# A change to a kernel

A Trainium2 kernel in raw Bass. Each change is traced through the code before it is run; then its result is given, and at the end why.

## The inputs

From the reference program:

~~~python
kernel_name = 'mk_sandwich_d1_jaxref_r8_8b87e7'
~~~

The reference program's inputs, by name, type and shape:

~~~text
L0_attn_hidden_states: float32 [2, 512, 512]
L0_attn_Wq_a: float32 [512, 192]
L0_attn_q_a_ln_w: float32 [192]
L0_attn_Wq_b: float32 [192, 6144]
L0_attn_Wkv_a: float32 [512, 128]
L0_attn_kv_a_ln_w: float32 [64]
L0_attn_Wkv_b: float32 [64, 8192]
L0_attn_Wo: float32 [4096, 512]
L0_ffn_w1q: float32 [1376, 128]
L0_ffn_a1: float32 [2, 512]
L0_ffn_b1: float32 [1376, 2]
L0_ffn_w3q: float32 [1376, 128]
L0_ffn_a3: float32 [2, 512]
L0_ffn_b3: float32 [1376, 2]
L0_ffn_w2q: float32 [512, 344]
L0_ffn_a2: float32 [2, 1376]
L0_ffn_b2: float32 [512, 2]
~~~

## The kernel

This version passes the check below. Parts that the changes do not touch are left out, as marked.

~~~python
import concourse.bass as bass
from concourse import mybir
import numpy as np
F32 = mybir.dt.float32
F32R = mybir.dt.float32r
ALU = mybir.AluOpType
ACT = mybir.ActivationFunctionType
AX = mybir.AxisListType
P = 128
BATCH, SEQ, D = 2, 512, 512
TOK = BATCH * SEQ
TB = TOK // P
QB = SEQ // P
DC = D // P
H, PAIRS = 32, 16
# ... lines 16 to 19 left out
SCALE = float(NOPE + ROPE) ** -0.5
# ... lines 21 to 25 left out
UNITS = 2 * QB
PU = BATCH * UNITS
HID, RANK = 1376, 2
# ... lines 29 to 33 left out
SV_COLS = 2 * RKV + 2 * D
# ... lines 35 to 38 left out
class Map:
    def __init__(self, nc, start, end):
        self.nc, self.at, self.end = nc, start, end
    def take(self, name, shape, dt=F32):
        t = self.nc.alloc_sbuf_tensor_at(name, shape, dt, offset=self.at)
        self.at += (4 * int(np.prod(shape[1:])) + 31) // 32 * 32
        assert self.at <= self.end, (name, self.at, self.end)
        return t
def build(nc, x_d, wa_d, lnw_d, cst_d, kcs_d, sq_d, sv_d, w13_d, bs_d, a13_d, a2_d, w2_d, b2_d, out_d):
    wvo_d = nc.dram_tensor("wvo_scratch", [PAIRS, P, D], F32, kind="Internal").ap()
    top = nc.sbuf_usable_end // 32 * 32
    start = (nc.sbuf_base + 63) // 64 * 64
    keep = Map(nc, start, top)
    ident = keep.take("ident", [P, P])
    keep_eps = keep.take("eps", [P, 8])
    cst = keep.take("cst", [P, 3 * SEQ + 8])
    ot = keep.take("ot", [P, TB, PAIRS, P])
    late = keep.at
# ... lines 57 to 61 left out
    att = Map(nc, late, top)
# ... lines 63 to 79 left out
    rb = att.take("rb", [P, QB, 2, RKV])
    rsb = att.take("rsb", [P, SEQ])
    vs = att.take("vs", [P, D])
    att.at += 32
    pt = att.take("pt", [P, 2, 2, QB, SEQ])
# ... lines 85 to 87 left out
    fir = Map(nc, start + 4 * P + 32 + CST_BYTES, late)
    xa = fir.take("xa", [P, TB, D])
    xn = fir.take("xn", [P, TB, D])
    xt_hi = fir.take("xt_hi", [P, 4, DC, P], F32R)
    xt_lo = fir.take("xt_lo", [P, 4, DC, P], F32R)
    qn = fir.take("qn", [P, TB, 2 * P])
    fi2 = Map(nc, att.at, top)
    wa = fi2.take("wa", [P, DC, LAT])
    wa_hi = fi2.take("wa_hi", [P, DC, LAT], F32R)
    wa_lo = fi2.take("wa_lo", [P, DC, LAT], F32R)
    lnw = fi2.take("lnw", [P, RQ + RKV])
    kcs = fi2.take("kcs", [P, QB, 2, ROPE])
    kra = fi2.take("kra", [P, TB, ROPE])
    krb = fi2.take("krb", [P, TB, ROPE])
    sqj = fi2.take("sqj", [P, 2, RQ])
    st1 = fi2.take("st1", [P, TB, 16])
    pro = Map(nc, late, top - 4 * 2 * PAIRS * D)
    wv_raw = pro.take("wv_raw", [P, 3, 2, D])
    o_s = pro.take("o_s", [P, 2, 2, PAIRS // 2, P], F32R)
# ... lines 107 to 119 stand in the diff
    w13_hi = ffn.take("w13_hi", [P, 2, HID], F32R)
    w13_lo = ffn.take("w13_lo", [P, 2, HID], F32R)
    bs_s = ffn.take("bs_s", [96, HID], F32R)
    xf_hi = ffn.take("xf_hi", [P, TOK], F32R)
    xf_lo = ffn.take("xf_lo", [P, TOK], F32R)
    b2 = ffn.take("b2", [P, D])
    a2 = ffn.take("a2", [P, RT, FOLD, 32])
    b2_s = ffn.take("b2_s", [P, D], F32R)
    l2 = ffn.take("l2", [P, 2, SEQ], F32R)
    sg = ffn.take("sg", [P, 2, SEQ])
    ff2 = Map(nc, top - 4 * 2 * PAIRS * D, top)
# ... lines 131 to 133 left out
    fs_lo = ff2.take("fs_lo", [P, 2, RT, SEQ], F32R)
    ff3 = Map(nc, late, late + 28 * 1024)
    wd = ff3.take("wd", [P, RT, D])
    wd_hi = ff3.take("wd_hi", [P, RT, D], F32R)
    wd_lo = ff3.take("wd_lo", [P, RT, D], F32R)
    z2 = ff3.take("z2", [P, 2, D])
# ... lines 140 to 147 stand in the diff
        return t % 2 if t else 6
    def sems(phase, words):
        return Semaphores((n, nc.alloc_semaphore(f"{phase}_{n}")) for n in words.split())
    f = sems("first", """eps_set table_set stats_made_raw ident_zero ident_made wa_in lnw_in cst_in kcs_in stats_made std_made rstd_made xn_made
        x_turned xt_hi_made xt_split wa_hi_made wa_split lat_made squares_summed std_rms_made rstd_rms_made
        qn_made krot_parts kvn_made qk_turned qk_hi_made qk_split""")
    x_in = [nc.alloc_semaphore(f"x_in{t}") for t in range(TB)]
    a = sems("attention", """sq_in sv_in wq_made wq_hi_made wq_split q_made q_rotated pe_added qt_hi_made qt_split
# ... lines 156 to 162 stand in the diff
        out_sent0 out_sent1""")
    xb = x_d.rearrange("b (t p) d -> (b t) p d", p=P)
    ob = out_d.rearrange("b (t p) d -> (b t) p d", p=P)
    block = nc.Block()
    with block:
        @block.sync
        def _(sp):
            sp.dma_start(xa[:, 0, :], xb[0]).then_inc(x_in[0], 16)
            sp.dma_start(wa[:, :, :], wa_d).then_inc(f.wa_in, 16)
            for t in range(1, 4):
                sp.dma_start(xa[:, t, :], xb[t]).then_inc(x_in[t], 16)
            sp.dma_start(lnw[:, :], lnw_d).then_inc(f.lnw_in, 16)
            sp.dma_start(kcs[:, :, :, :], kcs_d).then_inc(f.kcs_in, 16)
            sp.dma_start(sq[:, :], sq_d[0]).then_inc(a.sq_in, 16)
            for t in range(4, TB):
                sp.dma_start(xa[:, t, :], xb[t]).then_inc(x_in[t], 16)
            sp.dma_start(cst[:, :], cst_d).then_inc(f.cst_in, 16)
            sp.dma_start(sv[:, :], sv_d[0]).then_inc(a.sv_in, 16)
            with nc.sync.Fori(0, PAIRS - 1) as p:
                sp.wait_ge(a.wq_split, p + 1)
                sp.dma_start(sq[:, :], sq_d[bass.ds(p + 1, 1)].rearrange("a p n -> p (a n)")).then_inc(a.sq_in, 16)
                sp.wait_ge(a.wvo_made, p + 1)
                sp.dma_start(sv[:, :], sv_d[bass.ds(p + 1, 1)].rearrange("a p n -> p (a n)")).then_inc(a.sv_in, 16)
                sp.wait_ge(a.wvo_moved, p + 1)
                sp.dma_start(wvo_d[bass.ds(p, 1)].rearrange("a p n -> p (a n)"), vs[:, :]).then_inc(a.wvo_out, 16)
            sp.wait_ge(a.q_made, 4 * PAIRS)
            for k in range(PAIRS // 2):
                if k == 4:
                    sp.wait_ge(a.wvo_moved, PAIRS)
                    sp.dma_start(wvo_d[PAIRS - 1], vs[:, :]).then_inc(a.wvo_out, 16)
                if k >= 3:
                    sp.wait_ge(c.wv_split, 2 * (k - 2))
                if k == PAIRS // 2 - 1:
                    sp.wait_ge(a.wvo_out, 16 * PAIRS)
                sp.dma_start(wv_raw[:, k % 3, :, :], wvo_d[2 * k:2 * k + 2].rearrange("a p n -> p a n"))\
# ... lines 198 to 210 stand in the diff
            for sent in (g.out_sent0, g.out_sent1):
                sp.wait_ge(sent, 16 * (TB // 2))
        @block.gpsimd
        def _(pool):
            nc.gpsimd.memset(ident[:, :], 0.0).then_inc(f.ident_zero, 1)
            pool.wait_ge(f.ident_zero, 1)
            nc.gpsimd.affine_select(out=ident[:, :], in_=ident[:, :], compare_op=ALU.not_equal, fill=1.0,
                                    base=0, pattern=[[-1, P]], channel_multiplier=1).then_inc(f.ident_made, 1)
            for k in range(DC):
                pool.wait_ge(f.wa_hi_made, k + 1)
                nc.gpsimd.tensor_tensor(wa_lo[:, k, :], wa[:, k, :], wa_hi[:, k, :].bitcast(F32), ALU.subtract)\
                  .then_inc(f.wa_split, 1)
            def add_rotated(gi, h, spread_before=None):
# ... lines 224 to 226 left out
                nc.gpsimd.tensor_tensor(qrot[RKV:P, h, :], qrot[RKV:P, h, :], qswp[RKV:P, h, :], ALU.add)\
                  .then_inc(a.pe_added, 1)
            def spread(m, added, first=False):
# ... lines 230 to 234 left out
                nc.gpsimd.tensor_copy(rb[:, :, :, :],
                                      rinv.rearrange("p (h i) -> p i h", h=2).unsqueeze(3).to_broadcast([P, QB, 2, RKV]))\
# ... lines 237 to 243 left out
                        add_rotated(4 * p + 4 + h, h, 2 * p + 1 if h == 0 else None)
                spread(2 * p + 1, 4 * p + (4 if last else 6))
            for h in range(2):
                add_rotated(h, h)
            body(0, first=True)
# ... lines 249 to 254 stand in the diff
                    for k in range(1, FOLD):
                        pool.wait_ge(g.gu_made, 12 * hf + 4 * r + k + 1)
                        if (hf, r, k) != (0, 0, 1):
                            pool.wait_ge(g.fold_added, 3 * (3 * hf + r) + k - 1)
                        at = lambda q: (12 * hf + 4 * r + q) % 8
                        nc.gpsimd.tensor_tensor(fs[0:n, hf, r, :], gu[0:n, at(0), :] if k == 1 else fs[0:n, hf, r, :],
                                                gu[0:n, at(k), :], ALU.add).then_inc(g.fold_added, 1)
        @block.scalar
        def _(act):
            def lat_view(t):
                return bank[2 + t % 2]
            def weights_hi(w, first=False):
# ... lines 267 to 271 left out
                nc.scalar.activation(w1_hi[:, :, 0:RKV], pv[:, 0], ACT.Copy)
                nc.scalar.activation(w1_hi[:, :, RKV:P], rv[:, 0], ACT.Copy)
                nc.scalar.activation(w2[:, :, 0:RKV], pv[:, 1], ACT.Copy)
                nc.scalar.activation(w2[:, :, RKV:P], rv[:, 1], ACT.Copy).then_inc(a.wq_hi_made, 1)
            def query_hi(gi, b, h, s_done=None):
# ... lines 277 to 279 left out
                nc.scalar.activation(qt_hi[:, b, h, :], qrot[:, h, :], ACT.Copy).then_inc(a.qt_hi_made, 1)
            def exponent(U, k, s_first=False, old=None):
                n = P * (k % QB + 1)
# ... lines 283 to 287 left out
                nc.scalar.activation(pr[:, k % 4, 0:n], ss[:, k % 2, 0:n], ACT.Exp, bias=negmax[:, k % 8:k % 8 + 1],
                                     scale=-1.0, accum_out=rsum[:, k:k + 1]).then_inc(a.exp_made, 1)
            def move_p(U, k, old=None):
                i, h, b = k % QB, k // QB % 2, k // UNITS
# ... lines 292 to 294 left out
                nc.scalar.activation(pt[:, b, h, 0:i + 1, i * P:(i + 1) * P],
                                     bank[2 + k % 2][:, 0:(i + 1) * P].rearrange("p (j q) -> p j q", q=P),
                                     ACT.Copy).then_inc(a.p_moved, 1)
            def move_r(m, first=False):
# ... lines 299 to 301 left out
                nc.scalar.activation(rsb[:, :], bank[XB][:, :], ACT.Copy).then_inc(a.r_moved, 1)
            def split_weights(q):
                act.wait_ge((c.wv_in0, c.wv_in1, c.wv_in2)[q // 2 % 3], 16 * (q // 6 + 1))
                nc.scalar.activation(wv[:, slot(q), 0, :], wv_raw[:, q // 2 % 3, q % 2, :], ACT.Copy)\
                  .then_inc(c.wv_hi_made, 1)
            def split_output(t, hh):
                if t:
                    act.wait_ge(c.o_used, 2 * t + hh - 1)
                if hh:
                    act.wait_ge(a.o_scaled, 2 * PAIRS - (1 if t < QB else 0))
# ... lines 312 to 318 stand in the diff
                                     scale=cst[0:96, 3 * SEQ + 1:3 * SEQ + 2]).then_inc(c.lp_hi_made, 1)
            def second_deviation(u):
                act.wait_ge(c.dve_step, 7 * u + 7)
# ... lines 322 to 330 stand in the diff
                    if last and k == 6:
                        split_output(0, 0)
                    if last and k in (13, 14):
                        if k == 13:
                            act.wait_ge(a.o_made, 2 * PAIRS - 1)
# ... lines 336 to 344 left out
                    if k in (2, 4):
                        h = (k - 2) // 2
                        query_hi(4 * p + 2 + h, 1, h, None if first else PU * (p - 1) + UNITS + QB * (h + 1))
                    if k in (10, 12) and not last:
                        h = (k - 10) // 2
                        query_hi(4 * p + 4 + h, 0, h, PU * p + QB * (h + 1))
# ... lines 351 to 354 left out
                    if k == 9:
# ... lines 356 to 358 left out
                        nc.scalar.activation(vs[:, :], bank[XB][:, :], ACT.Copy).then_inc(a.wvo_moved, 1)
# ... lines 360 to 365 left out
            for t in range(TB + 4):
                if 0 <= t - 3 < TB:
                    u = t - 3
                    act.wait_ge(f.lat_made, u + 1)
                    nc.scalar.activation(sqj[:, 0, :], lat_view(u)[:, 0:RQ], ACT.Square, scale=RQ ** -0.5,
                                         accum_out=st1[:, u, 10:11]).then_inc(f.squares_summed, 1)
                    nc.scalar.activation(sqj[:, 1, 0:RKV], lat_view(u)[:, RQ:RQ + RKV], ACT.Square, scale=RKV ** -0.5,
                                         accum_out=st1[:, u, 11:12]).then_inc(f.squares_summed, 1)
# ... lines 374 to 376 left out
                if 0 <= t - 1 < TB:
# ... lines 378 to 381 left out
                    nc.scalar.activation(xt_hi[:, u % 4, :, :], bank[u % 2][:, :].rearrange("p (c n) -> p c n", c=DC),
                                         ACT.Copy).then_inc(f.xt_hi_made, 1)
                if 0 <= t - 4 < TB:
# ... lines 385 to 387 left out
                    nc.scalar.activation(ql_hi[:, :, u * P:(u + 1) * P],
                                         tq[:, 0:2 * P].rearrange("p (c n) -> p c n", c=2), ACT.Copy)
                    nc.scalar.activation(kt_hi[:, u * P:(u + 1) * P], tq[:, 2 * P:3 * P], ACT.Copy)\
                      .then_inc(f.qk_hi_made, 1)
                if t == 0:
                    act.wait_ge(f.wa_in, 16)
                    for k in range(DC):
                        nc.scalar.activation(wa_hi[:, k, :], wa[:, k, :], ACT.Copy).then_inc(f.wa_hi_made, 1)
# ... lines 396 to 411 left out
            split_output(0, 1)
            move_r(2 * PAIRS - 1)
            for q in range(10, PAIRS):
                if q == 10:
                    act.wait_ge(a.o_made, 2 * PAIRS)
                if q == 14:
                    act.wait_ge(a.o_scaled, 2 * PAIRS)
                split_weights(q)
# ... lines 420 to 453 stand in the diff
                act.wait_ge(g.fold_added, 3 * (3 * hf + r + 1))
                nc.scalar.activation(fs_hi[0:n, hf, r, :], fs[0:n, hf, r, :], ACT.Copy).then_inc(g.fs_hi_made, 1)
            def lora_down_hi(hf):
                act.wait_ge(g.la_made, RT * (hf + 1))
                nc.scalar.activation(l2[:, hf, :], bank[3][:, :], ACT.Copy, scale=LORA_SCALE).then_inc(g.l2_hi_made, 1)
            for hf in range(2):
                for n in range(12):
                    G, rows = 12 * hf + n, RROWS[n // FOLD]
                    act.wait_ge(g.gate_made, G + 1)
                    if G >= 2:
                        act.wait_ge(g.gu_made, G - 1)
                    nc.scalar.activation(sg[0:rows, G % 2, :], bank[5 + G % 2][0:rows, :], ACT.Silu)\
# ... lines 466 to 476 stand in the diff
                        nc.scalar.activation(wd_hi[:, :, :], wd[:, :, :], ACT.Copy).then_inc(g.wd_hi_made, 1)
                    if n in (7, 11):
                        down_hi(hf, n // FOLD - 1)
                    if G == 13:
                        down_hi(0, RT - 1)
                    if G == 14:
                        lora_down_hi(0)
                    if G == 7:
                        act.wait_ge(g.b2_in, 16)
                        nc.scalar.activation(b2_s[:, :], b2[:, :], ACT.Copy).then_inc(g.b2_hi_made, 1)
            down_hi(1, RT - 1)
            lora_down_hi(1)
            for t in range(TB):
# ... lines 490 to 493 left out
                nc.scalar.activation(z2[:, t % 2, :], bank[YB[t % 3]][:, :], ACT.Identity, scale=st3[:, t % 2, 9:10],
                                     bias=st3[:, t % 2, 10:11]).then_inc(g.z_made, 1)
        @block.vector
        def _(dve):
            def weights_lo(w):
# ... lines 499 to 501 left out
                for cols, src in ((slice(0, RKV), pv), (slice(RKV, P), rv)):
                    nc.vector.tensor_tensor(w1_lo[:, :, cols], src[:, 0], w1_hi[:, :, cols].bitcast(F32), ALU.subtract)
                    last = nc.vector.tensor_tensor(w2[64:P, :, cols], src[64:P, 1], w2[64:P, :, cols].bitcast(F32),
                                                   ALU.subtract)
                last.then_inc(a.wq_split, 1)
            def rotate_swapped(gi, h, first=False):
# ... lines 508 to 511 left out
                nc.vector.tensor_tensor(qswp[64:96, h, :], G[96:128, :], sin1[96:128, :], ALU.mult)
                nc.vector.tensor_tensor(qswp[96:128, h, :], G[64:96, :], sin1[64:96, :], ALU.mult)
            def rotate_own(gi, h, first=False):
                if not first:
                    dve.wait_ge(a.qt_split, gi - 1)
                nc.vector.tensor_tensor(qrot[:, h, :], bank[6 + h][:, :], cos1, ALU.mult).then_inc(a.q_rotated, 1)
            def query_lo(gi, b, h):
                dve.wait_ge(a.qt_hi_made, gi + 1)
                nc.vector.tensor_tensor(qt_lo[:, b, h, :], qrot[:, h, :], qt_hi[:, b, h, :].bitcast(F32), ALU.subtract)\
                  .then_inc(a.qt_split, 1)
            def mask_and_max(U, k, first=False):
                n = P * (k % QB + 1)
# ... lines 524 to 527 left out
                nc.vector.tensor_tensor_reduce(out=ss[:, k % 2, 0:n], in0=bank[k % 2][:, 0:n], in1=mask[:, SEQ - n:SEQ],
                                               scale=-SCALE, scalar=3.4e38, op0=ALU.add, op1=ALU.min,
                                               accum_out=negmax[:, k % 8:k % 8 + 1]).then_inc(a.s_masked, 1)
# ... lines 531 to 535 left out
            def scale_o(m, p, b):
                dve.wait_ge(a.r_moved, m + 1)
                dve.wait_ge(a.o_made, m + 1)
                nc.vector.tensor_tensor(ot[:, b * QB:(b + 1) * QB, bass.ds(p, 1), :].rearrange("p t a n -> p t (a n)"),
                                        bank[4][:, :].rearrange("p (t n) -> p t n", t=QB),
                                        rsb[:, :].rearrange("p (t n) -> p t n", t=QB), ALU.mult).then_inc(a.o_scaled, 1)
            def split_weights(q):
# ... lines 543 to 549 left out
                nc.vector.tensor_tensor(wv[:, slot(q), 1, :], raw, wv[:, slot(q), 0, :].bitcast(F32), ALU.subtract)\
                  .then_inc(c.wv_split, 1)
            def split_output(t, hh):
                dve.wait_ge(c.o_hi_made, 2 * t + hh + 1)
                nc.vector.tensor_tensor(o_s[:, hh, 1, :, :], ot[:, t, 8 * hh:8 * hh + 8, :],
                                        o_s[:, hh, 0, :, :].bitcast(F32), ALU.subtract).then_inc(c.o_split, 1)
            def lora_lo(u):
                dve.wait_ge(c.lp_hi_made, u + 1)
                for k, l in enumerate((lg, lu)):
                    last = nc.vector.scalar_tensor_tensor(l[64:96, u * P:(u + 1) * P], bank[4][64:96, 0:P],
                                                          cst[64:96, 3 * SEQ + k:3 * SEQ + k + 1],
                                                          l[64:96, u * P:(u + 1) * P].bitcast(F32),
                                                          ALU.mult, ALU.subtract)
                last.then_inc(c.lp_split, 1)
            def body(p, first=False, last=False):
                for k in range(PU):
# ... lines 566 to 568 left out
                    if last and k == 7:
                        split_output(0, 0)
# ... lines 571 to 605 left out
            def normalise(t):
# ... lines 607 to 609 left out
                nc.vector.tensor_scalar(xn[:, t, :], xa[:, t, :], st1[:, t, 6:7], st1[:, t, 9:10],
                                        ALU.subtract, ALU.mult).then_inc(f.xn_made, 1)
            moments(0)
            for t in range(TB + 4):
                if 0 <= t - 2 < TB:
                    u = t - 2
                    dve.wait_ge(f.xt_hi_made, u + 1)
                    nc.vector.tensor_tensor(xt_lo[:, u % 4, :, :], bank[u % 2][:, :].rearrange("p (c n) -> p c n", c=DC),
                                            xt_hi[:, u % 4, :, :].bitcast(F32), ALU.subtract).then_inc(f.xt_split, 1)
                if 0 <= t - 3 < TB:
                    u = t - 3
                    lat, q = bank[2 + u % 2], u % QB
# ... lines 622 to 626 left out
                    nc.vector.tensor_tensor(kra[:, u, :], lat[:, RQ + RKV:LAT], kcs[:, q, 0, :], ALU.mult)\
                      .then_inc(f.krot_parts, 1)
                    nc.vector.tensor_tensor(krb[:, u, 0:HR], lat[:, LAT - HR:LAT], kcs[:, q, 1, 0:HR], ALU.mult)\
                      .then_inc(f.krot_parts, 1)
                    nc.vector.tensor_tensor(krb[:, u, HR:ROPE], lat[:, RQ + RKV:LAT - HR], kcs[:, q, 1, HR:ROPE],
                                            ALU.mult).then_inc(f.krot_parts, 1)
                    dve.wait_ge(f.rstd_rms_made, u + 1)
                    rq, rc = st1[:, u, 14:15], st1[:, u, 15:16]
                    nc.vector.scalar_tensor_tensor(qn[:, u, 0:RQ], lat[:, 0:RQ], rq, lnw[:, 0:RQ], ALU.mult, ALU.mult)
                    nc.vector.scalar_tensor_tensor(qn[:, u, RQ:2 * P], lat[:, P:RQ], rq, lnw[:, P:RQ], ALU.mult, ALU.mult)\
                      .then_inc(f.qn_made, 1)
                    nc.vector.scalar_tensor_tensor(kvn[:, u, 0:RKV], lat[:, RQ:RQ + RKV], rc, lnw[:, RQ:RQ + RKV],
                                                   ALU.mult, ALU.mult)
                    dve.wait_ge(f.krot_parts, 3 * (u + 1))
                    nc.vector.tensor_tensor(kvn[:, u, RKV:P], kra[:, u, :], krb[:, u, :], ALU.add).then_inc(f.kvn_made, 1)
# ... lines 642 to 647 left out
                if 0 <= t - 4 < TB:
# ... lines 649 to 651 left out
                    nc.vector.tensor_tensor(ql_lo[:, :, u * P:(u + 1) * P],
                                            tq[:, 0:2 * P].rearrange("p (c n) -> p c n", c=2),
                                            ql_hi[:, :, u * P:(u + 1) * P].bitcast(F32), ALU.subtract)
                    nc.vector.tensor_tensor(kt_lo[:, u * P:(u + 1) * P], tq[:, 2 * P:3 * P],
                                            kt_hi[:, u * P:(u + 1) * P].bitcast(F32), ALU.subtract)\
# ... lines 657 to 673 left out
            split_output(0, 1)
# ... lines 675 to 683 left out
            def normalise_sum(u):
                dve.wait_ge(c.std2_made, u + 1)
                nc.vector.reciprocal(st2[:, 11:12], st2[:, 8:9]).then_inc(c.rstd2_made, 1)
                dve.wait_ge(c.rstd2_made, u + 1)
                nc.vector.tensor_scalar(xn2[:, :], x1[:, u, :], st2[:, 6:7], st2[:, 11:12],
                                        ALU.subtract, ALU.mult).then_inc(c.xn2_made, 1)
                dve.wait_ge(c.xn2_made, u + 1)
                if u:
# ... lines 692 to 707 stand in the diff
                    step(nc.vector.reciprocal(st2[:, 9:10], st2[:, 8:9]), c.dve_step)
                    step(nc.vector.tensor_scalar(st2[:, 10:11], st2[:, 6:7], st2[:, 9:10], -1.0, ALU.mult, ALU.mult),
                         c.dve_step)
                    dve.wait_ge(c.z_made, u + 1)
                    if u == 0:
                        dve.wait_ge(c.x1_in, 16)
                    step(nc.vector.tensor_tensor(x1[:, u, :], x1[:, u, :], xn2[:, :], ALU.add), c.dve_step)
# ... lines 715 to 722 stand in the diff
                                            ALU.subtract).then_inc(g.w_split, 1)
                if t == 6:
                    dve.wait_ge(g.bs_hi_made, 1)
                    nc.vector.tensor_tensor(bs_s[32:64, :], bs[32:64, :], bs_s[32:64, :].bitcast(F32), ALU.subtract)\
                      .then_inc(g.bs_split, 1)
                    dve.wait_ge(g.xf_hi_made, 1)
                    nc.vector.tensor_tensor(xf_lo[:, 0:SEQ], xft[:, 0:SEQ], xf_hi[:, 0:SEQ].bitcast(F32), ALU.subtract)\
                      .then_inc(g.xf_split, 1)
            def down_lo(hf, r):
                n = RROWS[r]
                dve.wait_ge(g.fs_hi_made, 3 * hf + r + 1)
                nc.vector.tensor_tensor(fs_lo[0:n, hf, r, :], fs[0:n, hf, r, :], fs_hi[0:n, hf, r, :].bitcast(F32),
                                        ALU.subtract).then_inc(g.fs_split, 1)
            def lora_down_lo(hf):
                dve.wait_ge(g.l2_hi_made, hf + 1)
                nc.vector.scalar_tensor_tensor(l2[:, hf, :], bank[3][:, :], cst[:, 3 * SEQ + 2:3 * SEQ + 3],
                                               l2[:, hf, :].bitcast(F32), ALU.mult, ALU.subtract).then_inc(g.l2_split, 1)
            for hf in range(2):
                for n in range(12):
# ... lines 742 to 747 left out
                    nc.vector.tensor_tensor(gu[0:rows, G % 8, :], bank[(7, 2)[G % 2]][0:rows, :], sg[0:rows, G % 2, :],
                                            ALU.mult).then_inc(g.gu_made, 1)
                    if G == 1:
                        normalise_sum(TB - 1)
                        lora_lo(TB - 2)
                    if G == 5:
                        lora_lo(TB - 1)
                        dve.wait_ge(g.xf_hi_made, 2)
                        nc.vector.tensor_tensor(xf_lo[:, SEQ:TOK], xft[:, SEQ:TOK], xf_hi[:, SEQ:TOK].bitcast(F32),
                                                ALU.subtract).then_inc(g.xf_split, 1)
                    if G == 6:
                        dve.wait_ge(g.wd_hi_made, 1)
                        nc.vector.tensor_tensor(wd_lo[:, :, :], wd[:, :, :], wd_hi[:, :, :].bitcast(F32), ALU.subtract)\
                          .then_inc(g.wd_split, 1)
                    if G == 8:
                        dve.wait_ge(g.b2_hi_made, 1)
                        nc.vector.scalar_tensor_tensor(b2[:, :], b2[:, :], cst[:, 3 * SEQ + 3:3 * SEQ + 4],
                                                       b2_s[:, :].bitcast(F32), ALU.mult, ALU.subtract)\
                          .then_inc(g.b2_lo_made, 1)
                        dve.wait_ge(g.b2_lo_made, 1)
                        nc.vector.tensor_scalar(b2_s[:, :], b2[:, :], cst[:, 3 * SEQ + 4:3 * SEQ + 5], None, ALU.mult)\
# ... lines 769 to 780 left out
            for t in range(TB + 1):
# ... lines 782 to 787 left out
                if t:
                    u = t - 1
                    dve.wait_ge(g.z_made, u + 1)
                    if u >= 2:
                        dve.wait_ge((g.out_sent0, g.out_sent1)[u % 2], 16 * (u // 2))
                    nc.vector.tensor_tensor(yo[:, u % 2, :], x1[:, u, :], z2[:, u % 2, :], ALU.add).then_inc(g.out_made, 1)
                if t < TB:
# ... lines 795 to 797 left out
                    nc.vector.tensor_scalar(st[:, 10:11], st[:, 6:7], st[:, 9:10], -1.0, ALU.mult, ALU.mult)\
                      .then_inc(g.shift_made, 1)
        @block.tensor
        def _(pe):
# ... lines 802 to 813 left out
            def query(gi, b, h, w=None, first=False):
# ... lines 815 to 818 left out
                out, tok = bank[6 + h][:, :], slice(b * SEQ, (b + 1) * SEQ)
# ... lines 820 to 822 left out
            def scores(U, k, gi, first=False):
                i, h, b = k % QB, k // QB % 2, k // UNITS
# ... lines 825 to 828 left out
                keys = slice(b * SEQ, b * SEQ + (i + 1) * P)
                three(bank[k % 2][:, 0:(i + 1) * P], qt_hi[:, b, h, i * P:(i + 1) * P], qt_lo[:, b, h, i * P:(i + 1) * P],
                      kt_hi[:, keys], kt_lo[:, keys], True, True).then_inc(a.s_made, 1)
            def turn_p(U, k, first=False):
# ... lines 833 to 835 left out
                for j in range(k % QB + 1):
                    last = nc.tensor.transpose(bank[2 + k % 2][:, j * P:(j + 1) * P], pr[:, k % 4, j * P:(j + 1) * P],
                                               ident[:, :])
                last.then_inc(a.p_turned, 1)
            def output(m, b, js, first=False):
# ... lines 841 to 844 left out
                for j in js:
                    for h in range(2):
                        last = nc.tensor.matmul(bank[4][RKV * h:RKV * (h + 1), j * P:SEQ], kvn[:, QB * b + j, 0:RKV],
                                                pt[:, b, h, j, j * P:SEQ], start=(j == 0), stop=(j == QB - 1),
                                                skip_group_check=True)
                if QB - 1 in js:
                    last.then_inc(a.o_made, 1)
            def turn_r(m):
                pe.wait_ge(a.rb_made, m + 1)
                for i in range(QB):
                    last = nc.tensor.transpose(bank[XB][:, i * P:(i + 1) * P], rb[:, i, :, :].rearrange("p h n -> p (h n)"),
                                               ident[:, :])
                last.then_inc(a.r_made, 1)
            def absorb_output(p):
                pe.wait_ge(a.sv_in, 16 * (p + 1))
                for h in range(2):
                    last = nc.tensor.matmul(bank[XB][RKV * h:RKV * (h + 1), :], sv[:, h * RKV:(h + 1) * RKV],
# ... lines 862 to 868 stand in the diff
                    q = 8 * hh + k
                    if t == 0:
                        pe.wait_ge(c.wv_split, q + 1)
                    last = three(bank[product(t)][:, :], o_s[:, hh, 0, k, :], o_s[:, hh, 1, k, :],
                                 wv[:, slot(q), 0, :], wv[:, slot(q), 1, :], q == 0, q == PAIRS - 1)
                if PAIRS // 2 - 1 in ks:
                    last.then_inc(c.o_used, 1)
            def body(p, first=False, last=False):
                for k in range(PU):
                    n = k + 2
                    if n < PU:
                        scores(PU * p + n, n, 4 * p + n // QB)
# ... lines 881 to 925 left out
            for t in range(TB + 4):
                if 0 <= t - 1 < TB:
# ... lines 928 to 931 left out
                    for k in range(DC):
                        last = nc.tensor.transpose(bank[u % 2][:, k * P:(k + 1) * P], xn[:, u, k * P:(k + 1) * P],
                                                   ident[:, :])
                    last.then_inc(f.x_turned, 1)
                if 0 <= t - 4 < TB:
# ... lines 937 to 944 left out
                    nc.tensor.transpose(tq[:, 0:P], qn[:, u, 0:P], ident[:, :])
                    nc.tensor.transpose(tq[:, P:2 * P], qn[:, u, P:2 * P], ident[:, :])
                    nc.tensor.transpose(tq[:, 2 * P:3 * P], kvn[:, u, :], ident[:, :]).then_inc(f.qk_turned, 1)
                if t == 2:
                    absorb_query(0)
                if t == TB:
                    pe.wait_ge(f.qk_split, QB)
                    for h in range(2):
                        query(h, 0, h, 0 if h == 0 else None, first=True)
                if 0 <= t - 2 < TB:
# ... lines 955 to 958 left out
                    for k in range(DC):
                        if u == 0:
                            pe.wait_ge(f.wa_split, k + 1)
                        last = three(bank[2 + u % 2][:, 0:LAT], xt_hi[:, u % 4, k, :], xt_lo[:, u % 4, k, :],
                                     wa_hi[:, k, :], wa_lo[:, k, :], k == 0, k == DC - 1)
                    last.then_inc(f.lat_made, 1)
                if t in (TB + 2, TB + 3):
                    scores(t - TB - 2, t - TB - 2, 0, first=True)
            body(0, first=True)
            with nc.tensor.Fori(1, PAIRS - 1) as p:
                body(p)
            body(PAIRS - 1, last=True)
# ... lines 971 to 990 stand in the diff
            project(0, 0, (6, 7))
# ... lines 992 to 1001 stand in the diff
                out = bank[5 + G % 2 if which == 0 else (7, 2)[G % 2]][0:rows, :]
                three(out, w13_hi[:, which, j:j + rows], w13_lo[:, which, j:j + rows], xf_hi[:, tok], xf_lo[:, tok],
                      True, False)
                return nc.tensor.matmul(out, bs_s[:, j:j + rows], (lg, lu)[which][0:96, tok], start=False, stop=True)
            def lora_down(hf, r):
# ... lines 1007 to 1018 left out
            pe.wait_ge(c.lp_split, QB)
            for hf in range(2):
                for n in range(12):
# ... lines 1022 to 1024 left out
                    if G == 12:
                        pe.wait_ge(g.xf_split, 2)
                        pe.wait_ge(c.lp_split, TB)
                    if G >= 2:
                        pe.wait_ge(g.silu_made, G - 1)
                    gate_or_up(0, G, n, hf).then_inc(g.gate_made, 1)
                    if G >= 2:
# ... lines 1032 to 1042 stand in the diff
                        lora_down(0, RT - 1)
            pe.wait_ge(g.wd_split, 1)
            pe.wait_ge(g.b2_split, 1)
            for t in range(TB):
                if t == 1:
                    lora_down(1, RT - 1)
                hf, q = t // QB, t % QB * P
                pe.wait_ge(g.fs_split, 3 * (hf + 1))
                pe.wait_ge(g.l2_split, hf + 1)
                if t >= 3:
                    pe.wait_ge(g.z_made, t - 2)
# ... lines 1054 to 1059 left out
def kernel(**inputs):
    import concourse.bacc as bacc
    from concourse.bass_utils import run_bass_kernel_spmd
    I = {k.removeprefix("L0_"): np.asarray(v) for k, v in inputs.items()}
    x = I["attn_hidden_states"]
    f32 = np.float32
    evens_odds = np.r_[0:ROPE:2, 1:ROPE:2]
    def put(shape, *parts):
        a = np.zeros(shape, f32)
        for at, v in parts:
            a[at] = v
        return a
    wkv_a = np.concatenate([I["attn_Wkv_a"][:, :RKV], I["attn_Wkv_a"][:, RKV:][:, evens_odds]], 1)
    wa = np.concatenate([I["attn_Wq_a"], wkv_a], 1).reshape(DC, P, LAT).transpose(1, 0, 2)
    lnw = np.broadcast_to(np.concatenate([I["attn_q_a_ln_w"], I["attn_kv_a_ln_w"]]), (P, RQ + RKV))
    inv = (1.0 / f32(10000.0) ** (np.arange(0, ROPE, 2, dtype=f32) / f32(ROPE))).astype(f32)
    ang = np.outer(np.arange(SEQ, dtype=f32), inv).astype(f32)
    cos, sin = np.cos(ang).astype(f32), np.sin(ang).astype(f32)
    cst = np.zeros((P, 3 * SEQ + 8), f32)
    cst[:, SEQ - P:SEQ] = np.where(np.arange(P)[None, :] > np.arange(P)[:, None], f32(-BIG), f32(0))
    cst[:64, SEQ:2 * SEQ] = 1
    cst[64:, SEQ:2 * SEQ] = np.concatenate([cos.T, cos.T])
# ... lines 1082 to 1086 left out
    for k in range(FOLD):
        cst[32 * k + RANK:32 * k + 2 * RANK, 3 * SEQ + 2] = LORA_SCALE
        cst[32 * k + 2 * RANK:32 * k + 3 * RANK, 3 * SEQ + 3] = 1
        cst[32 * k:32 * k + 3 * RANK, 3 * SEQ + 4] = [1] * RANK + [-1] * 2 * RANK
    kcs = np.concatenate([cos, cos, -sin, sin], 1).reshape(QB, P, 2, ROPE).transpose(1, 0, 2, 3)
    wq = I["attn_Wq_b"].reshape(RQ, H, NOPE + ROPE)
    wkv = I["attn_Wkv_b"].reshape(RKV, H, NOPE + VD)
    qT = wq[:, :, :NOPE].transpose(1, 2, 0)
    qT = np.concatenate([qT, qT[:, :, P:]], 2).reshape(PAIRS, 2, NOPE, 2 * P).transpose(0, 2, 1, 3)
    kT = wkv[:, :, :NOPE].transpose(1, 2, 0).reshape(PAIRS, 2, NOPE, RKV).transpose(0, 2, 1, 3)
    pe = wq[:, :, NOPE:][:, :, evens_odds].reshape(RQ, PAIRS, 2, ROPE).transpose(1, 0, 2, 3)
    sq = np.concatenate([qT.reshape(PAIRS, P, -1), kT.reshape(PAIRS, P, -1), pe[:, :P].reshape(PAIRS, P, -1),
                         np.concatenate([pe[:, P:], pe[:, P:]], 1).reshape(PAIRS, P, -1)], 2)
    vT = wkv[:, :, NOPE:].transpose(1, 2, 0).reshape(PAIRS, 2, VD, RKV).transpose(0, 2, 1, 3)
    wo = I["attn_Wo"].reshape(PAIRS, 2, VD, D).transpose(0, 2, 1, 3)
    sv = np.concatenate([vT.reshape(PAIRS, P, -1), wo.reshape(PAIRS, P, -1)], 2)
# ... lines 1103 to 1111 stand in the diff
                                  for g in range(3)])
    w2 = put((P, RT, D), *[((slice(0, RROWS[r]), r), I["ffn_w2q"].T[r * P:r * P + RROWS[r]]) for r in range(RT)])
    b2 = put((P, D), *[(slice(32 * k + g * RANK, 32 * k + (g + 1) * RANK), I["ffn_b2"].T)
                       for k in range(FOLD) for g in range(3)])
    nc = bacc.Bacc("TRN2", target_bir_lowering=False, num_devices=1)
    arrays = dict(x=x, wa=wa, lnw=lnw, cst=cst, kcs=kcs, sq=sq, sv=sv, w13=w13, bs=bs, a13=a13, a2=a2, w2=w2, b2=b2)
    arrays = {k: np.ascontiguousarray(v) for k, v in arrays.items()}
# ... lines 1119 to 1123 left out
~~~

## The check

Each version is built for the chip and then run in the instruction-level simulator with its race detector on. The run must end, and the outputs must be finite and agree with the reference within bounds. A version can fail by a data race, a semaphore race, a deadlock, NaN or inf, wrong values, a read of memory that it has not written, or a refusal by the build. The simulator fills memory that was never written with NaN and refuses most reads of bytes that still belong to an earlier tile.

## Change 1, to the kernel above

~~~diff
--- before.py
+++ after.py
@@ -107,13 +107,15 @@
     x1 = pro.take("x1", [P, TB, D])
     xn2 = pro.take("xn2", [P, D])
     fold = pro.take("fold", [P, P])
-    xn2t = pro.take("xn2t", [P, DC, P])
+    lt = pro.take("lt", [P, 96])
     xft = pro.take("xft", [P, TOK])
-    a13 = pro.take("a13", [P, DC, 96])
     lg = pro.take("lg", [P, TOK], F32R)
     lu = pro.take("lu", [P, TOK], F32R)
     w13 = pro.take("w13", [P, 2, HID])
     st2 = pro.take("st2", [P, 16])
+    pr2 = Map(nc, late, late + 4 * 6 * D)
+    a13 = pr2.take("a13", [P, 2 * RANK, D])
+    dot = pr2.take("dot", [P, 2, D])
     wv = Map(nc, top - 4 * 2 * PAIRS * D, top).take("wv", [P, PAIRS, 2, D], F32R)
     bs = nc.alloc_sbuf_tensor_at("bs", [96, HID], F32, offset=start + 4 * P + 32)
     ffn = Map(nc, start + 4 * P + 32 + CST_BYTES, late)
@@ -140,8 +142,6 @@
     yo = ff3.take("yo", [P, 2, D])
     st3 = ff3.take("st3", [P, 2, 16])
     bank = [nc.alloc_psum_tensor(f"bank{i}", [P, 512], F32) for i in range(8)]
-    def turned(u):
-        return 2 if u < TB - 1 else 0
     def slot(q):
         return (15, 14, 13, 12, 11, 10, 5, 4, 3, 2, 9, 8, 7, 6, 1, 0)[q]
     def product(t):
@@ -156,7 +156,7 @@
         s_made s_masked exp_made p_turned p_moved o_made rinv_made rb_made r_made r_moved o_scaled
         wvo_made wvo_moved wvo_out""")
     c = sems("projection", """rstd2_made xn2_made wv_in0 wv_in1 wv_in2 wv_copied wv_hi_made wv_split o_hi_made o_split o_used x1_in w13_in bs_in a13_in
-        dve_step act_step std1_made z_made std2_made fold_made y_turned xt2_moved xf_moved lp_made lp_hi_made lp_split""")
+        dve_step act_step std1_made z_made std2_made fold_made dots_raw dots_made o_lo_made lt_zero y_turned xt2_moved lp_hi_made lp_split""")
     g = sems("forward", """wd_in b2_in a2_in w_hi_made w_split xf_hi_made xf_split bs_hi_made bs_split bs_fixed wd_hi_made wd_split
         gate_made up_made silu_made gu_made la_made fold_added fs_hi_made fs_split l2_hi_made l2_split
         b2_hi_made b2_lo_made b2_split y_made moments_raw moments_made std_made rstd_made shift_made z_made out_made
@@ -198,13 +198,15 @@
                   .then_inc((c.wv_in0, c.wv_in1, c.wv_in2)[k % 3], 16)
             sp.wait_ge(a.o_scaled, 2 * PAIRS)
             sp.dma_start(x1[:, :, :], xb.rearrange("t p d -> p t d")).then_inc(c.x1_in, 16)
+            sp.wait_ge(c.wv_split, PAIRS)
+            sp.dma_start(a13[:, :, :], a13_d).then_inc(c.a13_in, 16)
             sp.dma_start(w13[:, :, :], w13_d).then_inc(c.w13_in, 16)
-            sp.dma_start(a13[:, :, :], a13_d).then_inc(c.a13_in, 16)
             sp.dma_start(bs[:, :], bs_d).then_inc(c.bs_in, 16)
             sp.wait_ge(c.o_used, 2 * TB)
             sp.dma_start(a2[:, :, :, :], a2_d).then_inc(g.a2_in, 16)
+            sp.dma_start(b2[:, :], b2_d).then_inc(g.b2_in, 16)
+            sp.wait_ge(c.dots_made, TB)
             sp.dma_start(wd[:, :, :], w2_d).then_inc(g.wd_in, 16)
-            sp.dma_start(b2[:, :], b2_d).then_inc(g.b2_in, 16)
             for t in range(TB):
                 sp.wait_ge(g.out_made, t + 1)
                 sp.dma_start(ob[t], yo[:, t % 2, :]).then_inc((g.out_sent0, g.out_sent1)[t % 2], 16)
@@ -249,6 +251,11 @@
             with nc.gpsimd.Fori(1, PAIRS - 1) as p:
                 body(p)
             body(PAIRS - 1, last=True)
+            for t in range(1, TB):
+                for hh in range(2):
+                    pool.wait_ge(c.o_hi_made, 2 * t + hh + 1)
+                    nc.gpsimd.tensor_tensor(o_s[:, hh, 1, :, :], ot[:, t, 8 * hh:8 * hh + 8, :],
+                                            o_s[:, hh, 0, :, :].bitcast(F32), ALU.subtract).then_inc(c.o_lo_made, 1)
             for hf in range(2):
                 for r in range(RT):
                     n = RROWS[r]
@@ -312,7 +319,7 @@
                 nc.scalar.activation(o_s[:, hh, 0, :, :], ot[:, t, 8 * hh:8 * hh + 8, :], ACT.Copy)\
                   .then_inc(c.o_hi_made, 1)
             def lora_hi(u):
-                act.wait_ge(c.lp_made, u + 1)
+                act.wait_ge(c.y_turned, u + 1)
                 nc.scalar.activation(lg[0:96, u * P:(u + 1) * P], bank[4][0:96, 0:P], ACT.Copy,
                                      scale=cst[0:96, 3 * SEQ:3 * SEQ + 1])
                 nc.scalar.activation(lu[0:96, u * P:(u + 1) * P], bank[4][0:96, 0:P], ACT.Copy,
@@ -322,9 +329,6 @@
                 nc.scalar.activation(st2[:, 8:9], st2[:, 7:8], ACT.Sqrt, bias=eps_ln).then_inc(c.std2_made, 1)
             def move_turned(u):
                 act.wait_ge(c.y_turned, u + 1)
-                if u:
-                    act.wait_ge(c.lp_made, u)
-                nc.scalar.activation(xn2t[:, :, :], bank[turned(u)][:, :].rearrange("p (c n) -> p c n", c=DC), ACT.Copy)
                 nc.scalar.activation(xft[:, u * P:(u + 1) * P], bank[3][:, 0:P], ACT.Copy).then_inc(c.xt2_moved, 1)
             def body(p, first=False, last=False):
                 for k in range(PU):
@@ -420,34 +424,33 @@
             for t in range(TB + 1):
                 if 0 < t < TB:
                     split_output(t, 1)
-                if 0 <= t - 3 < TB - 2:
-                    lora_hi(t - 3)
-                if 0 <= t - 2 < TB - 1:
-                    u = t - 2
-                    move_turned(u)
                 if 0 <= t - 1 < TB:
                     u = t - 1
                     act.wait_ge(c.dve_step, 7 * u + 2)
                     nc.scalar.activation(st2[:, 8:9], st2[:, 7:8], ACT.Sqrt, bias=eps_ln).then_inc(c.std1_made, 1)
                     act.wait_ge(c.dve_step, 7 * u + 4)
                     if u:
-                        act.wait_ge(c.y_turned, u)
+                        act.wait_ge(c.dots_made, u)
                     nc.scalar.activation(xn2[:, :], bank[product(u)][:, :], ACT.Identity, scale=st2[:, 9:10],
                                          bias=st2[:, 10:11]).then_inc(c.z_made, 1)
                     if t < TB:
                         second_deviation(u)
                 if t + 1 < TB:
                     split_output(t + 1, 0)
+                if 2 <= t < TB:
+                    move_turned(t - 2)
+                    lora_hi(t - 2)
                 if t == 4:
                     act.wait_ge(c.o_used, 6)
-                    act.wait_ge(c.o_split, 6)
+                    act.wait_ge(c.o_lo_made, 4)
                     act.wait_ge(c.w13_in, 16)
                 if t in (4, 5):
                     nc.scalar.activation(w13_hi[:, t - 4, :], w13[:, t - 4, :], ACT.Copy).then_inc(g.w_hi_made, 1)
                 if t == 6:
-                    act.wait_ge(c.o_split, 10)
+                    act.wait_ge(c.o_lo_made, 8)
                     act.wait_ge(c.bs_in, 16)
                     nc.scalar.activation(bs_s[:, :], bs[:, :], ACT.Copy).then_inc(g.bs_hi_made, 1)
+                    act.wait_ge(c.xt2_moved, QB)
                     nc.scalar.activation(xf_hi[:, 0:SEQ], xft[:, 0:SEQ], ACT.Copy).then_inc(g.xf_hi_made, 1)
             def down_hi(hf, r):
                 n = RROWS[r]
@@ -466,11 +469,13 @@
                       .then_inc(g.silu_made, 1)
                     if G == 1:
                         second_deviation(TB - 1)
+                        move_turned(TB - 2)
                         lora_hi(TB - 2)
                     if G == 4:
                         move_turned(TB - 1)
                     if G == 5:
                         lora_hi(TB - 1)
+                        act.wait_ge(c.xt2_moved, TB)
                         nc.scalar.activation(xf_hi[:, SEQ:TOK], xft[:, SEQ:TOK], ACT.Copy).then_inc(g.xf_hi_made, 1)
                     if G == 5:
                         act.wait_ge(g.wd_in, 16)
@@ -692,16 +697,26 @@
                     dve.wait_ge(c.y_turned, u)
                 nc.vector.tensor_reduce(fold[:, :], xn2[:, :].rearrange("p (c n) -> p n c", c=DC), AX.X, ALU.add)\
                   .then_inc(c.fold_made, 1)
+                if u == 0:
+                    dve.wait_ge(c.a13_in, 16)
+                    dve.wait_ge(c.lt_zero, 1)
+                for j in range(2 * RANK):
+                    if u or j >= 2:
+                        dve.wait_ge(c.dots_raw, 2 * RANK * u + j - 1)
+                    nc.vector.tensor_tensor_reduce(out=dot[:, j % 2, :], in0=xn2[:, :], in1=a13[:, j, :], scale=1.0, scalar=0.0,
+                                                   op0=ALU.mult, op1=ALU.add, accum_out=lt[:, j:j + 1])\
+                      .then_inc(c.dots_raw, 1)
+                dve.wait_ge(c.dots_raw, 2 * RANK * (u + 1))
+                nc.vector.tensor_copy(lt[:, 32:96].rearrange("p (g n) -> p g n", n=32)[:, :, 0:2 * RANK],
+                                      lt[:, 0:2 * RANK].unsqueeze(1).to_broadcast([P, 2, 2 * RANK]))\
+                  .then_inc(c.dots_made, 1)
             for q in range(10, PAIRS):
                 split_weights(q)
+            nc.vector.memset(lt[:, :], 0.0).then_inc(c.lt_zero, 1)
             for t in range(TB + 1):
                 if 0 <= t - 1 < TB:
                     dve.wait_ge(c.o_used, 2 * t)
                     statistics(st2, bank[product(t - 1)][:, :], c.dve_step)
-                if 0 < t < TB:
-                    split_output(t, 1)
-                if 0 <= t - 3 < TB - 2:
-                    lora_lo(t - 3)
                 if 0 <= t - 1 < TB:
                     u = t - 1
                     dve.wait_ge(c.std1_made, u + 1)
@@ -715,8 +730,8 @@
                     statistics(st2, x1[:, u, :], c.dve_step)
                     if t < TB:
                         normalise_sum(u)
-                if t + 1 < TB:
-                    split_output(t + 1, 0)
+                if 2 <= t < TB:
+                    lora_lo(t - 2)
                 if t in (4, 5):
                     dve.wait_ge(g.w_hi_made, t - 3)
                     nc.vector.tensor_tensor(w13_lo[:, t - 4, :], w13[:, t - 4, :], w13_hi[:, t - 4, :].bitcast(F32),
@@ -862,7 +877,10 @@
                                             sv[:, 2 * RKV + h * D:2 * RKV + (h + 1) * D], start=True, stop=True)
                 last.then_inc(a.wvo_made, 1)
             def project(t, hh, ks=range(PAIRS // 2)):
-                pe.wait_ge(c.o_split, 2 * t + hh + 1)
+                if t:
+                    pe.wait_ge(c.o_lo_made, 2 * t + hh - 1)
+                else:
+                    pe.wait_ge(c.o_split, hh + 1)
                 if t >= 2 and hh == 0:
                     pe.wait_ge(c.z_made, t - 1)
                 for k in ks:
@@ -971,20 +989,12 @@
             output(2 * PAIRS - 1, 1, [0, 1, 2, 3])
             def turn_y(u):
                 pe.wait_ge(c.fold_made, u + 1)
+                pe.wait_ge(c.dots_made, u + 1)
                 if u:
                     pe.wait_ge(c.xt2_moved, u)
-                for k in range(DC):
-                    nc.tensor.transpose(bank[turned(u)][:, k * P:(k + 1) * P], xn2[:, k * P:(k + 1) * P], ident[:, :])
-                nc.tensor.transpose(bank[3][:, 0:P], fold[:, :], ident[:, :]).then_inc(c.y_turned, 1)
-            def lora_latents(u):
-                pe.wait_ge(c.xt2_moved, u + 1)
-                if u:
                     pe.wait_ge(c.lp_split, u)
-                else:
-                    pe.wait_ge(c.a13_in, 16)
-                for k in range(DC):
-                    last = nc.tensor.matmul(bank[4][0:96, 0:P], a13[:, k, :], xn2t[:, k, :], start=(k == 0), stop=(k == DC - 1))
-                last.then_inc(c.lp_made, 1)
+                nc.tensor.transpose(bank[3][:, 0:P], fold[:, :], ident[:, :])
+                nc.tensor.transpose(bank[4][0:96, 0:P], lt[:, :], ident[:, :]).then_inc(c.y_turned, 1)
             pe.wait_ge(a.r_moved, 2 * PAIRS - 1)
             turn_r(2 * PAIRS - 1)
             pe.wait_ge(a.s_masked, PU * PAIRS)
@@ -992,10 +1002,9 @@
             project(0, 1)
             for t in range(1, TB):
                 project(t, 0)
+                if t >= 2:
+                    turn_y(t - 2)
                 project(t, 1)
-                turn_y(t - 1)
-                if t >= 2:
-                    lora_latents(t - 2)
             def gate_or_up(which, G, n, hf):
                 r, k = n // FOLD, n % FOLD
                 rows, j, tok = RROWS[r], k * W2C + r * P, slice(hf * SEQ, (hf + 1) * SEQ)
@@ -1032,11 +1041,11 @@
                         pe.wait_ge(g.gu_made, G - 1)
                     gate_or_up(1, G, n, hf).then_inc(g.up_made, 1)
                     if G == 0:
-                        lora_latents(TB - 2)
+                        turn_y(TB - 2)
                     if G == 4:
                         turn_y(TB - 1)
                     if G == 5:
-                        lora_latents(TB - 1)
+                        pe.wait_ge(c.xt2_moved, TB)
                     if n in (5, 9):
                         lora_down(hf, n // FOLD - 1)
                     if G == 13:
@@ -1103,9 +1112,7 @@
     w13 = np.stack([I["ffn_w1q"].T, I["ffn_w3q"].T], 1)
     bs = put((96, HID), *[(slice(32 * g + 2 * k, 32 * g + 2 * k + 2), I[n].T)
                           for g in range(3) for k, n in enumerate(("ffn_b1", "ffn_b3"))])
-    a13 = put((P, DC, 96), *[((slice(None), slice(None), slice(32 * g + 2 * k, 32 * g + 2 * k + 2)),
-                              I[n].reshape(RANK, DC, P).transpose(2, 1, 0))
-                             for g in range(3) for k, n in enumerate(("ffn_a1", "ffn_a3"))])
+    a13 = np.broadcast_to(np.concatenate([I["ffn_a1"], I["ffn_a3"]]), (P, 2 * RANK, D))
     a2r = I["ffn_a2"].reshape(RANK, FOLD, W2C)
     a2 = put((P, RT, FOLD, 32), *[((slice(0, RROWS[r]), r, slice(None), slice(g * RANK, (g + 1) * RANK)),
                                    a2r[:, :, r * P:r * P + RROWS[r]].transpose(2, 1, 0)) for r in range(RT)
~~~

### Trace

1. Inventory, in diff order.
 - SBUF: `xn2t` becomes `lt` [P,96]; `a13` becomes [P,4,512] and, with new `dot` [P,2,512], sits in `pr2` at `late`. `xft`, `lg`, `lu`, `w13` and `st2` shift down.
 - `turned` goes. Semaphores `lp_made` and `xf_moved` go; `dots_raw`, `dots_made`, `o_lo_made`, `lt_zero` come.
 - SP: `a13` waits `wv_split`; `b2` moves ahead; `wd` waits `dots_made`.
 - Pool: takes the `o_s` low halves for t>=1.
 - ACT: `lora_hi` and `move_turned` wait only `y_turned`; the loop is reordered; waits become `o_lo_made`; `xt2_moved` waits are added.
 - DVE: four dot products, a copy, a memset; output splits for t>=1 go.
 - PE: `project` waits `o_lo_made`; `turn_y` transposes `fold` to bank 3 and `lt` to bank 4; `lora_latents` goes.
 - Host: `a13` becomes a broadcast.

2. Does `pr2` fit, and who else owns those bytes? `a13` is 4*512*4 = 8192 bytes and `dot` 2*512*4 = 4096; the sum 12288 equals the limit 4*6*512, so the assert holds. `wv_raw` [P,3,2,D] covers the same 12288 bytes. Its readers are the ACT and DVE weight splits. SP has `sp.wait_ge(c.wv_split, PAIRS)` before the `a13` load, and DVE's subtract takes `wv[...,0,:]`, which ACT (for the first six weights DVE itself) made from the same raw slot (DVE's wait itself is in left-out lines). DVE writes `dot` after `a13_in`, so it inherits the order.

3. Next tenant: `ff3` puts `wd` at 0..6144 and `wd_hi` at 6144..12288. SP's `sp.wait_ge(c.dots_made, TB)` precedes `wd`; `wd_hi` follows `wd_in`. The eighth `dots_made` comes from `normalise_sum(TB - 1)` at G==1; ACT asks for `wd_in` at G==5, which is later. No circle there provided that G==1 progresses (step 9). `wd_lo`, `z2` and `yo` lie on `o_s`, finished at `o_used` 16.

4. Shifted buffers: does `lt`'s memset or the earlier placement of `w13` hit a live attention buffer? The memset follows DVE's split of q=15, whose ACT half follows `act.wait_ge(a.o_scaled, 2 * PAIRS)`. `w13` follows `wv_split` 16. The last wvo store from `vs` precedes the last `wv_raw` load by `wvo_out`. Attention is over in both cases. `pro` gets smaller, so space is not in doubt.

5. Pool splits. For (t,hh) Pool waits `o_hi_made` 2t+hh+1. ACT made that hi half after `o_used` 2t+hh-1, which is the completion of project(t-1,hh), so PE is done with both halves. Pool's count after (t,hh) is 2(t-1)+hh+1 = 2t+hh-1: (1,0) gives 1, (4,1) gives 8, (7,1) gives 14. PE waits exactly that, and for t=0 it waits `o_split` hh+1 from DVE's two remaining splits. The operands are fp32 or F32R in SBUF, never PSUM, which the Trainium skill forbids to GpSimd; `wa_lo` already uses the same form. Each core keeps to its own 16 partitions, and no output here is read by another Pool instruction.

6. `ffn` over `ot`, 8192 bytes per t. `w13_hi` and `w13_lo` reach 22016, t=0..2; ACT waits `o_used` 6 and `o_lo_made` 4, which is Pool through (2,1). `bs_s` and `xf_hi`/`xf_lo` reach 35712, t<=4; `o_lo_made` 8 is Pool through (4,1). `b2` begins at 35712 and still follows `o_used` 16, which implies all fourteen Pool splits. These match.

7. DVE dots. For u=0, j=0 and 1 need no wait; j=2 waits `dots_raw` 1, j=3 waits 2. For u=3, j=0 waits 11, so op (2,2), the last user of dot[0], is complete. The copy waits 4(u+1), which covers the same-engine read that the skill's VectorE page warns DRAIN does not protect. `lt` is reused only after `dve.wait_ge(c.y_turned, u)`, and `y_turned` now rides on the `lt` transpose, issued after the `fold` one; PE matmuls complete in program order. Does any column reach PE unwritten? The memset covers 0..95, with `lt_zero` waited at u=0.

8. ACT's wait before overwriting `xn2` changes from `y_turned` to `dots_made` u. PE no longer reads `xn2`. Its readers, the fold reduction and the dots, precede the `dots_made` copy in DVE's FIFO, and the dots are waited for explicitly. That is enough.

9. Deadlock by hand.
 - t=1: DVE `normalise_sum(0)` needs `std2_made` 1, `a13_in` and `lt_zero`, nothing from PE.
 - ACT t=2: z(1) needs `dots_made` 1; `split_output(3,0)` needs `o_used` 5 = project(2,0), which needs `o_lo_made` 3 and `z_made` 1; then `move_turned(0)` needs `y_turned` 1, issued by PE directly after project(2,0). DVE's `lora_lo(0)` then has `lp_hi_made` 1.
 - t=5: PE's `turn_y(3)` needs `dots_made` 4, `xt2_moved` 3 and `lp_split` 3, all from t=4.
 - t=6: ACT's `xt2_moved` 4 was made at its own t=5.
 - Tail: PE G==0 `turn_y(6)` needs `xt2_moved` 6 and `lp_split` 6 from t=7. ACT G==1 gives `std2_made` 8, then moves u=6; DVE G==1 does `normalise_sum(7)` and `lora_lo(6)`. PE G==4 `turn_y(7)` needs 8 dots, 7 moves and 7 splits: present. ACT G==4 moves u=7 after silu 4, which needs only gate 4, issued before `turn_y(7)`. No cycle.

10. PSUM. Bank 3: `turn_y(u)` waits `xt2_moved` u; `lora_down` reuses bank 3 from n==5 of the first half, behind the new `pe.wait_ge(c.xt2_moved, TB)`. Bank 4: `lp_split` u follows DVE's last read, itself after ACT's `lp_hi_made`. Banks 0 and 2 lose the old transposes. `up(1)` writes bank 2, last used by attention.

11. Values. `a13` rows are a1 then a3, matching columns 2k. `accum_out` with mult, add and seed 0 sums xn2*a. The copy puts the four dots at 32..35 and 64..67, the same three groups as before. Transposing [128,96] gives [96,128], the old layout of `bank[4][0:96, 0:P]`. xn2 column order matches a1's, since the old reshape was (RANK, DC, P).

12. Weighing. Overlays, counts, banks and layout all close. The riskiest new access is `a13`/`dot` over `wv_raw` and under `wd`, closed by `sp.wait_ge(c.wv_split, PAIRS)` and `sp.wait_ge(c.dots_made, TB)`. Residual risk lies in the left-out lines. The forecast is a pass.

Verdict before the run: it passes the check (chance of passing: 85 in 100).

### Result

The version passed the check.

## Why change 1 passed

A near version failed with a data race:

~~~text
RaceCondition: Single-core race (core 0)
WRITE(dot_93) without proper synchronization with prior op WRITE(dot_93) which is DVE instruction #1054, but this WRITE is only synchronized with DVE instructions through #1052.
Prior Instruction I-1876 : DVE TENSOR_TENSOR_REDUCE wait:S[projection_lt_zero]>=1 out=[dt.float32@dot_93_set:[[512, 128], [1, 512]], dt.float32@lt_94_set:[[96, 128], [1, 1]]] in=[dt.float32@xn2_91_set:[[512, 128], [1, 512]], dt.float32@a13_100_set:[[2048, 128], [1, 512]], 0, 1] isa_opcode=174 verify=True op_name=TENSOR_TENSOR_REDUCE rd1_en=True subdim=0 shape=CustomDveShape.TTSS imm2=0.0 row=2 perf_max=0 stateful=False 
[cut]
~~~

From that version to this one:

~~~diff
--- before.py
+++ after.py
@@ -108,5 +108,4 @@
     xn2 = pro.take("xn2", [P, D])
     fold = pro.take("fold", [P, P])
-    dot = pro.take("dot", [P, D])
     lt = pro.take("lt", [P, 96])
     xft = pro.take("xft", [P, TOK])
@@ -115,5 +114,7 @@
     w13 = pro.take("w13", [P, 2, HID])
     st2 = pro.take("st2", [P, 16])
-    a13 = Map(nc, late, late + 4 * 6 * D).take("a13", [P, 2 * RANK, D])
+    pr2 = Map(nc, late, late + 4 * 6 * D)
+    a13 = pr2.take("a13", [P, 2 * RANK, D])
+    dot = pr2.take("dot", [P, 2, D])
     wv = Map(nc, top - 4 * 2 * PAIRS * D, top).take("wv", [P, PAIRS, 2, D], F32R)
     bs = nc.alloc_sbuf_tensor_at("bs", [96, HID], F32, offset=start + 4 * P + 32)
@@ -450,4 +451,5 @@
                     act.wait_ge(c.bs_in, 16)
                     nc.scalar.activation(bs_s[:, :], bs[:, :], ACT.Copy).then_inc(g.bs_hi_made, 1)
+                    act.wait_ge(c.xt2_moved, QB)
                     nc.scalar.activation(xf_hi[:, 0:SEQ], xft[:, 0:SEQ], ACT.Copy).then_inc(g.xf_hi_made, 1)
             def down_hi(hf, r):
@@ -474,4 +476,5 @@
                     if G == 5:
                         lora_hi(TB - 1)
+                        act.wait_ge(c.xt2_moved, TB)
                         nc.scalar.activation(xf_hi[:, SEQ:TOK], xft[:, SEQ:TOK], ACT.Copy).then_inc(g.xf_hi_made, 1)
                     if G == 5:
@@ -699,5 +702,7 @@
                     dve.wait_ge(c.lt_zero, 1)
                 for j in range(2 * RANK):
-                    nc.vector.tensor_tensor_reduce(out=dot[:, :], in0=xn2[:, :], in1=a13[:, j, :], scale=1.0, scalar=0.0,
+                    if u or j >= 2:
+                        dve.wait_ge(c.dots_raw, 2 * RANK * u + j - 1)
+                    nc.vector.tensor_tensor_reduce(out=dot[:, j % 2, :], in0=xn2[:, :], in1=a13[:, j, :], scale=1.0, scalar=0.0,
                                                    op0=ALU.mult, op1=ALU.add, accum_out=lt[:, j:j + 1])\
                       .then_inc(c.dots_raw, 1)
~~~

The easiest place to break is the scratch output `dot`. Four `tensor_tensor_reduce` instructions per block write it back to back on DVE, and no printed line reads it.

In the near version all four wrote `dot[:, :]` with no wait between them. The message reports WRITE(dot_93) against the earlier WRITE(dot_93) of DVE instruction #1054, with synchronization only through #1052. I-1876 carries the `projection_lt_zero` wait, so it is the u=0, j=0 reduce. The later write is not named; likely it is j=1. The rule comes from the message: program order on DVE does not count as synchronization between two writes of the same bytes.

This version writes `dot[:, j % 2, :]` and waits `dve.wait_ge(c.dots_raw, 2 * RANK * u + j - 1)`. For u=0, j=1 takes the other half, j=2 waits 1 (j=0 done) and j=3 waits 2. For u=1, j=0 waits 3, so the previous block's j=2 is done; j=1 waits 4, so its j=3 is done. Every reuse of a half follows the completion of its last writer.

The second half fits: 8192 + 4096 = 12288 bytes, the limit of `pr2`.

The trace in hindsight. Step 7 decided it: it ran the `dots_raw` waits and showed each `dot` half free before reuse, the place where the near version raced. Step 12 ranked the overlay over `wv_raw` as riskier, and the run reports nothing against it.

Step 9 is false where it says silu 4 "needs only gate 4": for G=4 ACT also has `act.wait_ge(g.gu_made, G - 1)`, that is 3. DVE makes the third at G=2, after `normalise_sum(TB - 1)`, which does not wait on `turn_y(7)`, so no cycle follows.

Step 8's list of the readers of `xn2` is one short: DVE's add into `x1[:, u, :]` reads it too. That add is counted in `dve_step` before 7u+7, which ACT's `second_deviation(u)` waits for ahead of the next write of `xn2`, so the conclusion stands.

Step 2 left DVE's raw-slot wait to lines left out; step 10 does not say that the body of `lora_down` is left out as well. The pass settles these doubts for the simulator only; a chip was not run.

To carry over. When several instructions on DVE share a throwaway output, check write against write too: each reuse of a buffer half needs a wait or an explicit drain that proves its last writer complete, even if nothing reads the data.
